# A change to a kernel

A Trainium2 kernel in raw Bass. Each change is traced through the code before it is run; then its result is given, and at the end why.

## The reference

~~~python
import numpy as np
import jax
import jax.numpy as jnp
def _softmax(x, axis=-1):
    return jax.nn.softmax(x, axis=axis)
def _gelu(x):
    return jax.nn.gelu(x, approximate=True)
def _silu(x):
    return jax.nn.silu(x)
def _sigmoid(x):
    return jax.nn.sigmoid(x)
def _layernorm(x, axis=-1, eps=1e-05):
    m = jnp.mean(x, axis=axis, keepdims=True)
    v = jnp.var(x, axis=axis, keepdims=True)
    return (x - m) / jnp.sqrt(v + eps)
def _scatter_add(tgt, idx, src, axis=0):
    return tgt.at[idx].add(src)
def _segment_sum(src, seg, n):
    return jax.ops.segment_sum(src, seg, n)
kernel_name = 'mk_adj_resnorm_d1_adj_r2_a5696c'
def setup_inputs(seed: int=0):
    np.random.seed(seed)
    _w = jnp.asarray
    def _rec_inputs():
        import jax
        import jax.numpy as jnp
        _gk = jax.random.key(seed)
        x = -0.0005207 + 1.001 * jax.random.normal(jax.random.fold_in(_gk, 1), (4096, 128), jnp.float32)
        _a = jax.random.bernoulli(jax.random.fold_in(_gk, 2), 0.000488281, (4096, 4096))
        _a = jnp.logical_or(_a, jnp.swapaxes(_a, -1, -2))
        _a = jnp.logical_or(_a, jnp.eye(4096, dtype=bool))
        _af = _a.astype(jnp.float32)
        _af = _af * jax.random.uniform(jax.random.fold_in(_gk, 3), (4096, 4096), jnp.float32, 0.05, 5.41998)
        adj = _af
        return (x, adj)
    x, adj = _rec_inputs()
    def _L0_gnn_setup():
        import jax, jax.numpy as jnp
        import numpy as np
        N = 4096
        C = 128
        key = jax.random.key(seed)
        k1, k2, k3 = jax.random.split(key, 3)
        x = jax.random.normal(k1, (N, C), dtype=jnp.float32)
        evals = jax.random.uniform(k2, (N,), dtype=jnp.float32)
        evecs = jax.random.normal(k3, (N, N), dtype=jnp.float32)
        t = jnp.ones((1,), dtype=jnp.float32)
        return {'x': x, 'evals': evals, 'evecs': evecs, 't': t}
    _L0_gnn_all = _L0_gnn_setup()
    _L0_gnn_in = {k: v for k, v in _L0_gnn_all.items() if k in ('evals', 't')}
    del _L0_gnn_all
    return {'x': x, 'adj': adj, 'L0_gnn_evals': _L0_gnn_in['evals'], 'L0_gnn_t': _L0_gnn_in['t']}
def reference(x, adj, L0_gnn_evals, L0_gnn_t):
    import jax
    import jax.numpy as jnp
    def _L0_gnn_ref(x, evals, evecs, t):
        import jax, jax.numpy as jnp
        import numpy as np
        N = 4096
        C = 128
        t_eff = jnp.clip(t[0], 1e-08, None)
        x_spec = jnp.einsum('nk,nc->kc', evecs, x)
        coefs = jnp.exp(-evals * t_eff)[:, None]
        out = jnp.einsum('nk,kc->nc', evecs, coefs * x_spec)
        return out
    x = _layernorm(x + _L0_gnn_ref(x, L0_gnn_evals, adj, L0_gnn_t), axis=-1)
    return x
_drawn_inputs = setup_inputs
def setup_inputs(seed=0):
    import zlib
    import numpy as np
    out = dict(_drawn_inputs(seed))
    spreads = {}
    factors = {}
    for name, (base, spread) in spreads.items():
        noise = np.random.default_rng([zlib.crc32(name.encode()), seed]).standard_normal(out[name].shape)
        drawn = base * np.exp(spread * noise) if base else spread * noise
        out[name] = jnp.asarray(drawn.astype(out[name].dtype))
    for name, factor in factors.items():
        out[name] = (out[name] * factor).astype(out[name].dtype)
    return out
~~~

## The kernel

This version passes the check below.

~~~python
from contextlib import ExitStack
import concourse.bass as bass
from concourse import mybir
F32 = mybir.dt.float32
F32R = mybir.dt.float32r
ALU = mybir.AluOpType
ACT = mybir.ActivationFunctionType
P = 128
Q = 32
W = 512
U = W // P
BUFFERS = 4
KEPT = 8
PASSING = 2
TURN = 16
EPS = 1e-5
T_MIN = 1e-8
def heat_layernorm(nc: bass.Bass, x: bass.AP, adj: bass.AP, evals: bass.AP, t: bass.AP, out: bass.AP):
    N, C = x.shape
    G = N // W
    B = N // W
    GROUPS = B * G
    TILES = GROUPS * U
    LAG = G + 1
    KT = N // P
    TURNS = (GROUPS - LAG) // TURN
    TT = TURN * U
    LEAD = LAG * U
    TAIL = TILES - LEAD
    assert C == P and N % W == 0 and TURN == 2 * G == 2 * KEPT and B % 2 == 0 and LAG % 2 == 1
    def rows(a, g):
        if g % 2 == 0:
            return a.rearrange("(g p u) c -> g p u c", p=P, u=U)[g]
        return a.rearrange("(g u p) c -> g p u c", p=P, u=U)[g]
    adj_by_quadrant = adj.rearrange("(g m r) k -> g r m k", r=Q, m=W // Q)
    with ExitStack() as ctx:
        def sb(name, shape, dt=F32):
            return ctx.enter_context(nc.sbuf_tensor(name, shape, dt))
        def sem(name):
            return ctx.enter_context(nc.semaphore(name))
        kept = sb("kept", [P, KEPT, U, W])
        passing = sb("passing", [P, PASSING, U, W])
        again = sb("again", [P, PASSING, W // Q, P])
        x_hi = sb("x_hi", [P, G, U, C], F32R)
        x_lo = sb("x_lo", [P, G, U, C], F32R)
        acc = sb("acc", [P, G, W])
        a_hi = sb("a_hi", [P, BUFFERS, W], F32R)
        a_lo = sb("a_lo", [P, BUFFERS, W], F32R)
        at_hi = sb("at_hi", [P, BUFFERS, W], F32R)
        at_lo = sb("at_lo", [P, BUFFERS, W], F32R)
        y_sb = sb("y_sb", [P, 2, W])
        s_hi = sb("s_hi", [P, 2, 2, U, C], F32R)
        s_lo = sb("s_lo", [P, 2, 2, U, C], F32R)
        ident = sb("ident", [P, P])
        evals_sb = sb("evals_sb", [KT, 2, P])
        t_sb = sb("t_sb", [KT, 1])
        neg_t = sb("neg_t", [KT, 1])
        coef_rows = sb("coef_rows", [KT, 2, P])
        coef = sb("coef", [P, 2, KT])
        eps_sb = sb("eps_sb", [P, 1])
        stats = sb("stats", [P, U, 6])
        mean_var = sb("mean_var", [P, 2, U, 2])
        std = sb("std", [P, 2, U])
        rstd = sb("rstd", [P, 2, U])
        shift = sb("shift", [P, 2, U])
        y_ps = ctx.enter_context(nc.psum_tensor("y_ps", [P, 2, W], F32))
        o_ps = ctx.enter_context(nc.psum_tensor("o_ps", [P, 2, W], F32))
        at_ps = ctx.enter_context(nc.psum_tensor("at_ps", [P, U, W], F32))
        x_loaded = [sem(f"x_loaded{g}") for g in range(G)]
        kept_loaded = [sem(f"kept_loaded{k}") for k in range(KEPT)]
        passing_loaded = [sem(f"passing_loaded{k}") for k in range(PASSING)]
        again_loaded = [sem(f"again_loaded{k}") for k in range(PASSING)]
        spectrum_loaded = sem("spectrum_loaded")
        out_stored = sem("out_stored")
        ident_zeroed = sem("ident_zeroed")
        ident_ready = sem("ident_ready")
        t_ready = sem("t_ready")
        eps_ready = sem("eps_ready")
        coef_rows_ready = sem("coef_rows_ready")
        coef_transposed = sem("coef_transposed")
        coef_ready = sem("coef_ready")
        x_hi_ready = sem("x_hi_ready")
        x_lo_ready = sem("x_lo_ready")
        x_transposed = sem("x_transposed")
        a_hi_ready = sem("a_hi_ready")
        a_lo_ready_dve = sem("a_lo_ready_dve")
        a_lo_ready_pool = sem("a_lo_ready_pool")
        first_done = sem("first_done")
        at_transposed = sem("at_transposed")
        at_turned = sem("at_turned")
        at_hi_ready = sem("at_hi_ready")
        at_lo_ready_dve = sem("at_lo_ready_dve")
        at_lo_ready_pool = sem("at_lo_ready_pool")
        second_done = sem("second_done")
        acc_written = sem("acc_written")
        y_copied = sem("y_copied")
        y_transposed = sem("y_transposed")
        s_scaled = sem("s_scaled")
        s_hi_ready = sem("s_hi_ready")
        s_ready = sem("s_ready")
        rows_transposed = sem("rows_transposed")
        stats_ready = sem("stats_ready")
        mean_var_ready = sem("mean_var_ready")
        std_ready = sem("std_ready")
        rstd_ready = sem("rstd_ready")
        shift_ready = sem("shift_ready")
        rows_ready = sem("rows_ready")
        def adj_tile(n):
            i = n // U
            return kept[:, i // 2 % KEPT, n % U] if i % 2 == 0 else passing[:, i // 2 % PASSING, n % U]
        def hi_order(j):
            if j * U <= TAIL:
                return [[j * U + u] for u in range(U)]
            return [[j * U + u, (j + 1) * U + u] if j % 2 == 0 else [] for u in range(U)]
        def hi_count(m):
            if m < TAIL + U:
                return m + 1
            return m // (2 * U) * (2 * U) + 2 * (m % U) + 1 + odd(m)
        def own(m):
            return m // U // 2 * U + m % U + 1
        def odd(m):
            return m // U % 2 == 1
        def on_pool(m):
            return m >= TAIL and odd(m)
        def pool_count(m):
            return sum(on_pool(k) for k in range(TAIL, m + 1))
        def turned_tile(m):
            return passing[:, (m // U // 2 + 1) % PASSING, m % U]
        def at_tile(m):
            return turned_tile(m) if on_pool(m) else at_ps[:, m % U]
        def at_hi_tile(m):
            return (a_hi if m >= TAIL and (m - TAIL) // BUFFERS % 2 == 0 else at_hi)[:, m % BUFFERS]
        def at_lo_tile(m):
            return (a_lo if m >= TAIL and (m - TAIL) // BUFFERS % 2 == 0 else at_lo)[:, m % BUFFERS]
        def finished(i):
            return i - LAG - 1 - (GROUPS - G)
        def s_made(i):
            return [(i // G - 1, i % G)] if i % G < 2 and G <= i <= GROUPS + 1 else []
        out_rows = [kept[:, 0:2].rearrange("p k u w -> p (k u) w")[:, g] for g in range(G)]
        block = ctx.enter_context(nc.Block())
        @block.sync
        def _(sp):
            def load_kept(i, turn=0):
                sp.dma_start(kept[:, i // 2 % KEPT], rows(adj, i % G)[:, :, bass.ts(turn * 2 + i // G, W)]
                             ).then_inc(kept_loaded[i // 2 % KEPT], 16)
            def load_passing(i, turn=0):
                sp.dma_start(passing[:, i // 2 % PASSING], rows(adj, i % G)[:, :, bass.ts(turn * 2 + i // G, W)]
                             ).then_inc(passing_loaded[i // 2 % PASSING], 16)
            def load_again(j, turn=0):
                for b in range(U):
                    columns = bass.ds(turn * (2 * W) + (j // G * W + b * P), P)
                    sp.dma_start(again[b * Q:(b + 1) * Q, j // 2 % PASSING], adj_by_quadrant[j % G, :, :, columns]
                                 ).then_inc(again_loaded[j // 2 % PASSING], 16)
            def step(i, turn=0):
                j = i - LAG
                if i % 2 == 1:
                    if 0 <= j and i + 7 < GROUPS:
                        sp.wait_ge(at_transposed, turn * (TT // 2) + own(j * U + U - 1))
                        load_kept(i + 7, turn)
                    if i + 4 < GROUPS:
                        sp.wait_ge(first_done, turn * TT + (i + 1) * U)
                        load_passing(i + 4, turn)
                elif 0 <= j and j + 4 < GROUPS:
                    sp.wait_ge(at_turned, turn * (TT // 2) + own(j * U + U - 1))
                    load_again(j + 4, turn)
            for i in range(LAG + 6):
                if i < G:
                    sp.dma_start(acc[:, i].rearrange("p (u c) -> p u c", u=U), rows(x, i)).then_inc(x_loaded[i], 16)
                if i % 2 == 0:
                    load_kept(i)
                elif i < 4:
                    load_passing(i)
                elif i <= LAG + 2:
                    step(i - 4)
                if i == LAG + 1:
                    load_again(1)
                if i == LAG + 3:
                    load_again(3)
            with sp.Fori(0, TURNS) as turn:
                for i in range(LAG, LAG + TURN):
                    step(i, turn)
            for i in range(LAG + TURNS * TURN, GROUPS + LAG):
                step(i)
            for g in range(G):
                sp.wait_ge(rows_ready, U * (g + 1))
                sp.dma_start(rows(out, g), out_rows[g].rearrange("p (u c) -> p u c", u=U)).then_inc(out_stored, 16)
            sp.wait_ge(out_stored, 16 * G)
        @block.gpsimd
        def _(pool):
            pool.memset(ident[:], 0.0).then_inc(ident_zeroed, 1)
            pool.wait_ge(ident_zeroed, 1)
            pool.affine_select(out=ident[:], in_=ident[:], compare_op=ALU.not_equal, fill=1.0, base=0,
                               pattern=[[-1, P]], channel_multiplier=1).then_inc(ident_ready, 1)
            pool.dma_start(evals_sb[:, 0], evals.rearrange("(k p) -> k p", p=P)).then_inc(spectrum_loaded, 16)
            for b in range(B):
                pool.dma_start(evals_sb[b * U:(b + 1) * U, 1].rearrange("k (b c) -> k b c", c=Q),
                              evals[b * W:(b + 1) * W].rearrange("(b k c) -> k b c", k=U, c=Q)
                              ).then_inc(spectrum_loaded, 16)
            pool.dma_start(t_sb[:], t.rearrange("(a b) -> a b", a=1).to_broadcast([KT, 1])).then_inc(spectrum_loaded, 16)
            def split_low(n, turn=0):
                pool.wait_ge(a_hi_ready, turn * TT + (n + 1))
                pool.tensor_tensor(a_lo[:, n % BUFFERS], adj_tile(n), a_hi[:, n % BUFFERS].bitcast(F32),
                                   ALU.subtract).then_inc(a_lo_ready_pool, 1)
            with pool.Fori(0, TURNS) as turn:
                for n in range(LEAD, LEAD + TT):
                    split_low(n, turn)
            for n in range(LEAD + TURNS * TT, TILES):
                split_low(n)
            for m in range(TAIL, TILES):
                if on_pool(m):
                    pool.wait_ge(at_hi_ready, hi_count(m))
                    pool.tensor_tensor(at_lo_tile(m), turned_tile(m), at_hi_tile(m).bitcast(F32),
                                       ALU.subtract).then_inc(at_lo_ready_pool, 1)
        @block.scalar
        def _(act):
            def split_x_high(g):
                act.wait_ge(x_loaded[g], 16)
                act.activation(x_hi[:, g], acc[:, g].rearrange("p (u c) -> p u c", u=U), ACT.Copy).then_inc(x_hi_ready, 1)
            def split_high(n, turn=0):
                i = n // U
                if n % U == 0 and i % 2 == 0:
                    act.wait_ge(kept_loaded[i // 2 % KEPT], turn * 16 + 16 * (i // 2 // KEPT + 1))
                if n % U == 0 and i % 2 == 1:
                    act.wait_ge(passing_loaded[i // 2 % PASSING],
                                turn * (16 * TURN // 2 // PASSING) + 16 * (i // 2 // PASSING + 1))
                if n >= BUFFERS:
                    act.wait_ge(first_done, turn * TT + (n + 1 - BUFFERS))
                act.activation(a_hi[:, n % BUFFERS], adj_tile(n), ACT.Copy).then_inc(a_hi_ready, 1)
            def split_high_transposed(m, turn=0):
                if odd(m):
                    act.wait_ge(at_turned, turn * (TT // 2) + own(m))
                    act.wait_ge(second_done, turn * TT + (m + 1 - (2 * BUFFERS if m >= TAIL else BUFFERS)))
                else:
                    act.wait_ge(at_transposed, turn * (TT // 2) + own(m))
                if TAIL <= m < TAIL + BUFFERS:
                    act.wait_ge(first_done, m + 1 - TAIL + TILES - BUFFERS)
                act.activation(at_hi_tile(m), at_tile(m), ACT.Copy).then_inc(at_hi_ready, 1)
            def copy_y(b, turn=0):
                act.wait_ge(first_done, turn * TT + G * U * (b + 1))
                if b >= 1:
                    act.wait_ge(s_ready, turn * 4 + 2 * b)
                act.activation(y_sb[:, 0], y_ps[:, b % 2], ACT.Copy).then_inc(y_copied, 1)
                act.activation(y_sb[:, 1].rearrange("p (k b c) -> p k b c", k=U, c=Q),
                               y_ps[:, b % 2].rearrange("p (b k c) -> p k b c", k=U, c=Q), ACT.Copy).then_inc(y_copied, 1)
            def split_s_high(b, order, turn=0):
                act.wait_ge(s_scaled, turn * 4 + (2 * b + order + 1))
                if b >= 2:
                    act.wait_ge(second_done, turn * TT + G * U * (b - 1))
                act.activation(s_hi[:, b % 2, order], y_sb[:, order].rearrange("p (u c) -> p u c", u=U), ACT.Copy).then_inc(s_hi_ready, 1)
            def deviation(g):
                act.wait_ge(mean_var_ready, g + 1)
                if g >= 2:
                    act.wait_ge(rstd_ready, g - 1)
                act.activation(std[:, g % 2], mean_var[:, g % 2, :, 1], ACT.Sqrt, bias=eps_sb[:]).then_inc(std_ready, 1)
            def normalise(g, u):
                act.wait_ge(shift_ready, g + 1)
                act.activation(out_rows[g][:, u * C:(u + 1) * C], y_ps[:, g % 2, u * C:(u + 1) * C], ACT.Identity,
                               scale=rstd[:, g % 2, u:u + 1], bias=shift[:, g % 2, u:u + 1]).then_inc(rows_ready, 1)
            def step(i, turn=0):
                j = i - LAG
                for u in range(U):
                    if i < GROUPS:
                        split_high(i * U + u, turn)
                    if u == 2 and i + 1 < G:
                        split_x_high(i + 1)
                    for b, order in s_made(i):
                        if order == 0 and u == 2:
                            copy_y(b, turn)
                    if j >= 0:
                        for m in hi_order(j)[u]:
                            split_high_transposed(m, turn)
                    for b, order in s_made(i - 1):
                        if u == 1:
                            split_s_high(b, order, turn)
                    if u == 1 and finished(i) >= 1:
                        deviation(finished(i) - 1)
                    if u == 3 and finished(i) >= 1:
                        normalise(finished(i) - 1, 0)
                    if u < 3 and finished(i) >= 2:
                        normalise(finished(i) - 2, u + 1)
            split_x_high(0)
            for g in range(G):
                step(g)
                act.wait_ge(x_transposed, g + 1)
                act.wait_ge(x_lo_ready, g + 1)
                act.activation(acc[:, g], at_ps[:, g % U], ACT.Copy).then_inc(acc_written, 1)
                if g == G - 2:
                    act.wait_ge(spectrum_loaded, 16 * (B + 2))
                    act.wait_ge(t_ready, 1)
                    act.activation(coef_rows[:], evals_sb[:], ACT.Exp, scale=neg_t[:]).then_inc(coef_rows_ready, 1)
            step(G)
            with act.Fori(0, TURNS) as turn:
                for i in range(LAG, LAG + TURN):
                    step(i, turn)
            act.wait_ge(eps_ready, 1)
            for i in range(LAG + TURNS * TURN, GROUPS + LAG):
                step(i)
            for u in range(1, U):
                normalise(G - 3, u)
            for g in (G - 2, G - 1):
                deviation(g)
                for u in range(U):
                    normalise(g, u)
        @block.vector
        def _(dve):
            dve.memset(eps_sb[:], EPS).then_inc(eps_ready, 1)
            def split_low(n):
                dve.wait_ge(a_hi_ready, n + 1)
                dve.tensor_tensor(a_lo[:, n % BUFFERS], adj_tile(n), a_hi[:, n % BUFFERS].bitcast(F32),
                                  ALU.subtract).then_inc(a_lo_ready_dve, 1)
            def split_x_low(g):
                dve.wait_ge(x_hi_ready, g + 1)
                dve.tensor_tensor(x_lo[:, g], acc[:, g].rearrange("p (u c) -> p u c", u=U),
                                  x_hi[:, g].bitcast(F32), ALU.subtract).then_inc(x_lo_ready, 1)
            def turn_tile(m, turn=0):
                j = m // U
                if m % U == 0:
                    dve.wait_ge(again_loaded[j // 2 % PASSING],
                                turn * (16 * U * TURN // 2 // PASSING) + 16 * U * (j // 2 // PASSING + 1))
                if not on_pool(m):
                    dve.wait_ge(at_lo_ready_dve, turn * TT + (m - U + 1))
                elif m < TAIL + 4 * U:
                    dve.wait_ge(first_done, TILES - (2 * U if m < TAIL + 2 * U else 0))
                else:
                    dve.wait_ge(at_lo_ready_pool, pool_count(m - 4 * U))
                k = m % U
                dve.transpose(at_tile(m).rearrange("p (m r) -> p m r", r=Q),
                              again[:, j // 2 % PASSING, :, k * Q:(k + 1) * Q]).then_inc(at_turned, 1)
            def split_low_transposed(m, turn=0):
                dve.wait_ge(at_hi_ready, turn * TT + hi_count(m))
                dve.tensor_tensor(at_lo_tile(m), at_tile(m),
                                  at_hi_tile(m).bitcast(F32), ALU.subtract).then_inc(at_lo_ready_dve, 1)
            def accumulate(j, turn=0):
                dve.wait_ge(second_done, turn * TT + U * (j + 1))
                dve.tensor_tensor(acc[:, j % G], o_ps[:, j % 2], acc[:, j % G], ALU.add).then_inc(acc_written, 1)
            def scale_s(b, order, turn=0):
                dve.wait_ge(y_transposed, turn * 4 + (2 * b + order + 1))
                c = coef[:, order, bass.ds(turn * (2 * U) + b * U, U)].unsqueeze(2).to_broadcast([P, U, C])
                dve.tensor_tensor(y_sb[:, order].rearrange("p (u c) -> p u c", u=U),
                                  y_ps[:, b % 2].rearrange("p (u c) -> p u c", u=U), c, ALU.mult).then_inc(s_scaled, 1)
            def split_s_low(b, order, turn=0):
                dve.wait_ge(s_hi_ready, turn * 4 + (2 * b + order + 1))
                dve.tensor_tensor(s_lo[:, b % 2, order], y_sb[:, order].rearrange("p (u c) -> p u c", u=U),
                                  s_hi[:, b % 2, order].bitcast(F32), ALU.subtract).then_inc(s_ready, 1)
            def statistics(g):
                dve.wait_ge(rows_transposed, g + 1)
                for u in range(U):
                    dve.bn_stats(stats[:, u], y_ps[:, g % 2, u * C:(u + 1) * C]).then_inc(stats_ready, 1)
                dve.wait_ge(stats_ready, U * (g + 1))
                if g >= 2:
                    dve.wait_ge(std_ready, g - 1)
                for u in range(U):
                    last = dve.bn_aggr(mean_var[:, g % 2, u], stats[:, u])
                last.then_inc(mean_var_ready, 1)
            def shift_and_scale(g):
                dve.wait_ge(std_ready, g + 1)
                if g >= 2:
                    dve.wait_ge(rows_ready, U * (g - 1))
                dve.reciprocal(rstd[:, g % 2], std[:, g % 2]).then_inc(rstd_ready, 1)
                dve.wait_ge(rstd_ready, g + 1)
                dve.scalar_tensor_tensor(shift[:, g % 2], mean_var[:, g % 2, :, 0], -1.0, rstd[:, g % 2],
                                         ALU.mult, ALU.mult).then_inc(shift_ready, 1)
            def tile_step(i, u, turn=0):
                j = i - LAG
                m = j * U + u
                for b, order in s_made(i):
                    if u == 3:
                        scale_s(b, order, turn)
                for b, order in s_made(i - 1):
                    if u == 0:
                        split_s_low(b, order, turn)
                if u == 0 and finished(i) >= 1:
                    shift_and_scale(finished(i) - 1)
                if u == 3 and finished(i) >= 0:
                    statistics(finished(i))
                ahead = 4 if m + 4 < TAIL + U else 8
                if j >= 0 and m + ahead < TILES and odd(m + ahead):
                    turn_tile(m + ahead, turn)
                if j >= 0 and m + 2 < TILES and not on_pool(m + 2):
                    split_low_transposed(m + 2, turn)
            def step(i, turn=0):
                for u in range(1, U):
                    tile_step(i, u, turn)
                tile_step(i + 1, 0, turn)
                if i >= LAG:
                    accumulate(i - LAG, turn)
            split_x_low(0)
            for n in range(LEAD):
                split_low(n)
                if n % U == 2 and n // U + 1 < G:
                    split_x_low(n // U + 1)
                if n == (G - 2) * U:
                    dve.wait_ge(spectrum_loaded, 16 * (B + 2))
                    dve.tensor_scalar(neg_t[:], t_sb[:], T_MIN, -1.0, ALU.max, ALU.mult).then_inc(t_ready, 1)
                if n == (G - 1) * U:
                    dve.wait_ge(coef_transposed, 1)
                    dve.tensor_copy(coef[:].rearrange("p o k -> p (o k)"), o_ps[:, 0, 0:2 * KT]).then_inc(coef_ready, 1)
            dve.wait_ge(coef_ready, 1)
            for u in range(U):
                tile_step(G, u)
            split_low_transposed(0)
            split_low_transposed(1)
            tile_step(LAG, 0)
            with dve.Fori(0, TURNS) as turn:
                for i in range(LAG, LAG + TURN):
                    step(i, turn)
            for i in range(LAG + TURNS * TURN, GROUPS + LAG):
                step(i)
            statistics(G - 1)
            shift_and_scale(G - 1)
        @block.tensor
        def _(pe):
            pe.wait_ge(ident_ready, 1)
            def transpose_tiles(m):
                for u in range(U):
                    last = pe.transpose(at_ps[:, m % U, u * P:(u + 1) * P],
                                        kept[:, m // U // 2 % KEPT, u, m % U * P:(m % U + 1) * P], ident[:])
                last.then_inc(at_transposed, 1)
            def first_product(n, turn=0):
                i, y = n // U, y_ps[:, n // U // G % 2]
                g, u = i % G, n % U
                first, end = g == 0 and u == 0, g == G - 1 and u == U - 1
                hi, lo = a_hi[:, n % BUFFERS], a_lo[:, n % BUFFERS]
                pe.wait_ge(a_hi_ready, turn * TT + (n + 1))
                if first and i // G >= 2:
                    pe.wait_ge(s_scaled, turn * 4 + 2 * (i // G - 1))
                pe.matmul(y, x_hi[:, g, u], hi, start=first, stop=False)
                pe.matmul(y, x_lo[:, g, u], hi, start=False, stop=False)
                if n < LEAD:
                    pe.wait_ge(a_lo_ready_dve, n + 1)
                else:
                    pe.wait_ge(a_lo_ready_pool, turn * TT + (n + 1 - LEAD))
                pe.matmul(y, x_hi[:, g, u], lo, start=False, stop=end).then_inc(first_done, 1)
            def second_product(m, turn=0):
                j, k, o = m // U, m % U, o_ps[:, m // U % 2]
                s_h, s_l = s_hi[:, j // G % 2, j % 2, k], s_lo[:, j // G % 2, j % 2, k]
                hi, lo = at_hi_tile(m), at_lo_tile(m)
                if k == 0:
                    if j % G < 2:
                        pe.wait_ge(s_ready, turn * 4 + (2 * (j // G) + j % G + 1))
                    pe.wait_ge(acc_written, turn * TURN + (G + j - 1))
                pe.wait_ge(at_hi_ready, turn * TT + hi_count(m))
                pe.matmul(o, s_h, hi, start=k == 0, stop=False)
                pe.matmul(o, s_l, hi, start=False, stop=False)
                if on_pool(m):
                    pe.wait_ge(at_lo_ready_pool, pool_count(m))
                elif m >= TAIL:
                    pe.wait_ge(at_lo_ready_dve, m + 1 - pool_count(m))
                else:
                    pe.wait_ge(at_lo_ready_dve, turn * TT + (m + 1))
                pe.matmul(o, s_h, lo, start=False, stop=k == U - 1).then_inc(second_done, 1)
            def transpose_y(b, order, turn=0):
                pe.wait_ge(y_copied, turn * 4 + 2 * (b + 1))
                if order == 1:
                    pe.wait_ge(s_scaled, turn * 4 + (2 * b + 1))
                for k in range(U):
                    last = pe.transpose(y_ps[:, b % 2, k * C:(k + 1) * C], y_sb[:, order, k * P:(k + 1) * P], ident[:])
                last.then_inc(y_transposed, 1)
            def transpose_rows(g):
                pe.wait_ge(acc_written, GROUPS + g + 1)
                if g >= 2:
                    pe.wait_ge(rows_ready, U * (g - 1))
                for u in range(U):
                    last = pe.transpose(y_ps[:, g % 2, u * C:(u + 1) * C], acc[:, g, u * P:(u + 1) * P], ident[:])
                last.then_inc(rows_transposed, 1)
            def transpose_x(g):
                pe.wait_ge(x_loaded[g], 16)
                if g >= U:
                    pe.wait_ge(acc_written, g - U + 1)
                for u in range(U):
                    last = pe.transpose(at_ps[:, g % U, u * P:(u + 1) * P], acc[:, g, u * C:(u + 1) * C], ident[:])
                last.then_inc(x_transposed, 1)
            def step(i, turn=0):
                j = i - LAG
                for u in range(U):
                    m = j * U + u
                    if j >= 0 and m + 3 < TILES and not odd(m + 3):
                        transpose_tiles(m + 3)
                    if i < GROUPS:
                        first_product(i * U + u, turn)
                    if u == 2 and i + 1 < G:
                        transpose_x(i + 1)
                    for b, order in s_made(i):
                        if u == 1:
                            transpose_y(b, order, turn)
                    if j >= 0:
                        second_product(m, turn)
                    if u == 1 and finished(i) >= 0:
                        transpose_rows(finished(i))
            transpose_x(0)
            for g in range(G):
                pe.wait_ge(x_lo_ready, g + 1)
                step(g)
                if g == G - 2:
                    pe.wait_ge(coef_rows_ready, 1)
                    for order in range(2):
                        last = pe.transpose(o_ps[:, 0, order * KT:(order + 1) * KT], coef_rows[:, order],
                                            ident[0:KT, 0:KT])
                    last.then_inc(coef_transposed, 1)
            step(G)
            pe.wait_ge(acc_written, G)
            for m in range(3):
                transpose_tiles(m)
            with pe.Fori(0, TURNS) as turn:
                for i in range(LAG, LAG + TURN):
                    step(i, turn)
            for i in range(LAG + TURNS * TURN, GROUPS + LAG):
                step(i)
            transpose_rows(G - 1)
def kernel(x, adj, L0_gnn_evals, L0_gnn_t):
    import numpy as np
    from concourse import bacc
    from concourse.bass_utils import run_bass_kernel_spmd
    nc = bacc.Bacc("TRN2", target_bir_lowering=False, num_devices=1)
    given = {"x": x, "adj": adj, "evals": L0_gnn_evals, "t": L0_gnn_t}
    arrays = {name: np.ascontiguousarray(a) for name, a in given.items()}
    ins = [nc.dram_tensor(name, a.shape, mybir.dt.from_np(a.dtype), kind="ExternalInput").ap()
           for name, a in arrays.items()]
    out = nc.dram_tensor("out", arrays["x"].shape, F32, kind="ExternalOutput").ap()
    heat_layernorm(nc, *ins, out)
    return run_bass_kernel_spmd(nc, [arrays], core_ids=[0]).results[0]["out"]
~~~

## The check

Each version is built for the chip and then run in the instruction-level simulator with its race detector on. The run must end, and the outputs must be finite and agree with the reference within bounds. A version can fail by a data race, a semaphore race, a deadlock, NaN or inf, wrong values, a read of memory that it has not written, or a refusal by the build. The simulator fills memory that was never written with NaN and refuses most reads of bytes that still belong to an earlier tile. The race detector takes semaphore waits and drains, with what follows from them, as order. Queue order serves between TensorE's matmuls and transposes, except in the row-tile case below; on another engine it does not order a compute instruction's write after an earlier compute instruction's read, whatever the distance. It also counts as data races, when nothing orders them, two engines on one PSUM bank and 32-partition quadrant, reads included; two matmuls from different row tiles of one tiling mode into one bank and quadrant; and two Pool instructions in which different Q7 cores both read or both write the same 16 partitions, the cores being counted from each operand's start partition. A wait on an engine's compute instruction covers its earlier compute instructions. Most reads of SBUF or PSUM bytes last written under another tensor's name are refused, padding included.

## Change 1, to the kernel above

~~~diff
--- before.py
+++ after.py
@@ -105,6 +105,7 @@
         rstd_ready = sem("rstd_ready")
         shift_ready = sem("shift_ready")
         rows_ready = sem("rows_ready")
+        rows_ready_dve = sem("rows_ready_dve")
         def adj_tile(n):
             i = n // U
             return kept[:, i // 2 % KEPT, n % U] if i % 2 == 0 else passing[:, i // 2 % PASSING, n % U]
@@ -181,10 +182,15 @@
                     step(i, turn)
             for i in range(LAG + TURNS * TURN, GROUPS + LAG):
                 step(i)
-            for g in range(G):
+            for g in range(G - 1):
                 sp.wait_ge(rows_ready, U * (g + 1))
                 sp.dma_start(rows(out, g), out_rows[g].rearrange("p (u c) -> p u c", u=U)).then_inc(out_stored, 16)
-            sp.wait_ge(out_stored, 16 * G)
+            last_rows = out_rows[G - 1].rearrange("p (u c) -> p u c", u=U)
+            sp.wait_ge(rows_ready, U * G - U // 2)
+            sp.dma_start(rows(out, G - 1)[:, :U // 2], last_rows[:, :U // 2]).then_inc(out_stored, 16)
+            sp.wait_ge(rows_ready_dve, U // 2)
+            sp.dma_start(rows(out, G - 1)[:, U // 2:], last_rows[:, U // 2:]).then_inc(out_stored, 16)
+            sp.wait_ge(out_stored, 16 * (G + 1))
         @block.gpsimd
         def _(pool):
             pool.memset(ident[:], 0.0).then_inc(ident_zeroed, 1)
@@ -299,7 +305,7 @@
                 normalise(G - 3, u)
             for g in (G - 2, G - 1):
                 deviation(g)
-                for u in range(U):
+                for u in range(U if g < G - 1 else U // 2):
                     normalise(g, u)
         @block.vector
         def _(dve):
@@ -381,7 +387,8 @@
             def step(i, turn=0):
                 for u in range(1, U):
                     tile_step(i, u, turn)
-                tile_step(i + 1, 0, turn)
+                if i < GROUPS + LAG - 1:
+                    tile_step(i + 1, 0, turn)
                 if i >= LAG:
                     accumulate(i - LAG, turn)
             split_x_low(0)
@@ -406,8 +413,14 @@
                     step(i, turn)
             for i in range(LAG + TURNS * TURN, GROUPS + LAG):
                 step(i)
+            tile_step(GROUPS + LAG, 0)
             statistics(G - 1)
             shift_and_scale(G - 1)
+            dve.wait_ge(shift_ready, G)
+            for u in range(U // 2, U):
+                dve.tensor_scalar(out_rows[G - 1][:, u * C:(u + 1) * C], y_ps[:, (G - 1) % 2, u * C:(u + 1) * C],
+                                  rstd[:, (G - 1) % 2, u:u + 1], shift[:, (G - 1) % 2, u:u + 1],
+                                  ALU.mult, ALU.add).then_inc(rows_ready_dve, 1)
         @block.tensor
         def _(pe):
             pe.wait_ge(ident_ready, 1)
~~~

### Trace

1. The hunks, in order.
- Hunk 1 adds the semaphore `rows_ready_dve`.
- Hunk 2 (SP): the store loop runs to `G - 1`. The last group goes out in two DMAs, `[:, :2]` after `rows_ready` and `[:, 2:]` after `rows_ready_dve`. The final wait becomes `16 * (G + 1)`. It touches `out`, `out_rows[7]` and `out_stored`.
- Hunk 3 (ACT): `normalise(7, u)` runs for u = 0, 1 only. It touches `y_ps[:, 1]`, `out_rows[7]` and the total of `rows_ready`.
- Hunk 4 (DVE): `step` skips `tile_step(i + 1, 0)` for the last i.
- Hunk 5 (DVE): that `tile_step` is issued after the loop. After `shift_and_scale(7)` come a wait on `shift_ready` and two `tensor_scalar` instructions from `y_ps[:, 1]` into `out_rows[7]`.

2. Constants. N = 4096, C = 128, U = 4, G = B = 8, GROUPS = 64, TILES = 256, LAG = 9, TURNS = 55 // 16 = 3, TAIL = 220. The loop covers i = 9..56 and the static tail `range(57, 73)` covers 57..72. `finished(i)` = i − 9 − 1 − 56 = i − 66.

3. Hunk 4. Does the guard `i < 72` change any other trip? Inside the `Fori`, i is a Python value 9..24, so the guard holds. In the tail it holds for 57..71 and fails only at i = 72. The new order at i = 72 is tile steps u = 1..3, `accumulate(63)`, then `tile_step(73, 0)`.

4. What does `tile_step(73, 0)` contain? j = 64, m = 256. `s_made(73)` and `s_made(72)` are empty because both exceed GROUPS + 1 = 65. `finished(73)` = 7, so `shift_and_scale(6)` is issued. `m + ahead` and `m + 2` are at least 256, so no tile work follows. The hunk only swaps `accumulate(63)` and `shift_and_scale(6)`.

5. Can the swap deadlock? `accumulate(63)` waits `second_done >= 256`. The last `second_product` calls need `at_hi_ready` from ACT.
- `hi_order(63)`: 252 > 220 and j is odd, so the lists are empty. Tiles 248..255 are split in ACT's step 71 (j = 62).
- ACT's step 72 holds `deviation(5)`, `normalise(4, ·)` and `normalise(5, 0)`. These need `shift_ready >= 6`, from `shift_and_scale(5)` in `tile_step(72, 0)`, which DVE still issues in step 71.
- PE's step 72 holds `transpose_rows(6)`, waiting `acc_written >= 71` (8 + 63, that is `accumulate(62)`) and `rows_ready >= 20`.

None of these needs `shift_ready >= 7`, so `accumulate(63)` can start. It writes `acc[:, 7]` and reads `o_ps[:, 1]`, while `shift_and_scale(6)` touches slot 0 of `rstd` and `shift`. The two share no bytes.

6. Hunk 3, the count of `rows_ready`. Groups 0..6 give 28 and group 7 gives 2, a total of 30. The waiters are:
- SP at 4, 8, …, 28, then `U * G - U // 2` = 30.
- `transpose_rows(7)` at `U * (g - 1)` = 24.
- `shift_and_scale(7)` at 24.

Every value is reachable and ACT is the only incrementer. `rows_ready_dve` gets two increments from DVE and one wait at 2.

7. Hunk 2, shapes. g = 7 is odd, so `rows(out, 7)` is `(g u p) c -> g p u c` at index 7, shape [128, 4, 128]. Each half is [128, 2, 128] with contiguous runs of 128 fp32. The DRAM halves are rows 3584..3839 and 3840..4095, which are disjoint. The first DMA reads columns 0..255 of `out_rows[7]` after 30, the second reads columns 256..511 after `rows_ready_dve >= 2`. There are 7 + 2 = 9 stores and the wait is 16 · 9 = 144. The Trainium skill, "DMA: Bandwidth & Descriptors", warns about partial counts on a semaphore shared by DMAs in flight. The only wait here is for the full sum.

8. Hunk 5, operands. `tensor_scalar` has one tensor input from PSUM, two fp32 [128, 1] pointer scalars in SBUF and an fp32 SBUF output. DVE may read PSUM and both scalars share a dtype. The result is y · rstd + shift, with shift = −mean · rstd, which equals ACT's `Identity` form. `shift[:, 1]` and `rstd[:, 1]` are written by DVE itself. `dve.wait_ge(shift_ready, G)` covers the shift write, and the earlier `wait_ge(rstd_ready, 8)` covers the reciprocal.

9. Who wrote `y_ps[:, 1]`? `transpose_rows(7)` did, and `statistics(7)` waits `rows_transposed >= 8` earlier on DVE, so the data is there.

10. The destination. `out_rows[7]` is `kept[:, 1, 3]`, since (k u) index 7 is k = 1, u = 3. Slot 1 last held group i = 50 (25 % 8 = 1). Its readers were ACT's and Pool's splits, covered by `first_done`, and PE's `transpose_tiles` for j = 50. All precede, through PE's waits and queue order, `rows_transposed >= 8`. DVE writes columns 256..511 and ACT columns 0..255 under the same tensor name, so the SBUF writes do not overlap.

11. Are the two readers of `y_ps[:, 1]` ordered? `y_ps` is [128, 2, 512] fp32, so each slot is 2 KiB per partition, one bank. Group 7 uses slot 7 % 2 = 1.
- ACT: `normalise(7, 0)` and `normalise(7, 1)` run `act.wait_ge(shift_ready, g + 1)` with value 8, then read columns 0..127 and 128..255 on all 128 partitions.
- DVE: `dve.wait_ge(shift_ready, G)` with value 8, then reads columns 256..383 and 384..511 on all 128 partitions.

Both engines are released by the same increment, the one on the `scalar_tensor_tensor` of `shift_and_scale(7)`.

12. Is there a wait from one side on the other? DVE's last wait on `rows_ready` is 24, which covers `normalise` up to group 5. Its wait `std_ready >= 8` covers `deviation(7)` and ACT's earlier instructions, which include group 6 but not `normalise(7, ·)`, issued later. ACT never waits on `rows_ready_dve`, and `shift_ready >= 8` covers only DVE instructions before the new ones. SP waits on both semaphores, but only afterwards, and it feeds nothing back. The four reads are therefore unordered across the two engines.

13. Do disjoint columns help? The check counts two engines on one PSUM bank and 32-partition quadrant as a data race, reads included. The Trainium skill, "PSUM — Partial Sum Buffer", states that a ScalarE read against a VectorE read in one bank and quadrant raises a collision even at disjoint columns. Here all four quadrants of the bank are shared. In the earlier version DVE's last reads of that bank were the `bn_stats` of `statistics(7)`, ordered before ACT by `shift_ready`. The new reads come after that increment.

14. Weighing. The counts, shapes, operands and the reorder of steps 3 to 10 close. One fault stands: ACT's `normalise(7, 0..1)` and DVE's new `tensor_scalar` pair read the bank of `y_ps[:, 1]` with no wait between them. The missing order does not depend on the schedule, and nothing found fails earlier in the run. The forecast is a data race, a PSUM bank conflict at the very end of the kernel.

Verdict before the run: it fails with a data race (chance of passing: 3 in 100).

### Result

The version failed with a data race.

~~~text
PsumBankConflict: PSUM bank conflict (core 0): Activation READ(y_ps) and the earlier DVE READ(y_ps) both use PSUM bank 1, partitions 0-31, and nothing orders them: the earlier instruction is DVE instruction #589 and engine Activation is only synchronized with DVE instructions through #587.
Prior Instruction I-2725 : DVE TensorScalarPtr out=[dt.float32@kept_set+3968:[[16384, 128], [1, 128]]] in=[dt.float32@y_ps_set+896:[[1024, 128], [1, 128]], dt.float32@rstd_set+7:[[8, 128], [1, 1]], dt.float32@shift_set+7:[[8, 128], [1, 1]]] op0=AluOpType.mult reverse0=False op1=AluOpType.add reverse1=False apply_transpose=False is_tensor_scalar_addr=False is_scalar_tensor_tensor=False is_tensor_tensor_scan=False negate_second_output=False  update:S[rows_ready_dve]++1
Current Instruction I-1855 : ACT Activation wait:S[shift_ready]>=8 out=[dt.float32@kept_set+3584:[[16384, 128], [1, 128]]] in=[dt.float32@y_ps_set+512:[[1024, 128], [1, 128]], dt.float32@shift_set+4:[[8, 128], [1, 1]], dt.float32@rstd_set+4:[[8, 128], [1, 1]], 0] func=ActivationFunctionType.Identity  update:S[rows_ready]++1
~~~

## Trying a fix

Steps 12 and 13 found this. DVE #589 is the `tensor_scalar` for u = 3 (`y_ps_set+896`); Activation, synchronized only through #587, reads `y_ps_set+512` in `normalise(7, 0)`. A separate bank for DVE's half keeps the engines parallel, where a wait between them would serialize them.

~~~diff
--- before.py
+++ after.py
@@ -139,4 +139,8 @@
             return [(i // G - 1, i % G)] if i % G < 2 and G <= i <= GROUPS + 1 else []
         out_rows = [kept[:, 0:2].rearrange("p k u w -> p (k u) w")[:, g] for g in range(G)]
+        def rows_ps(g, u):
+            if g == G - 1 and u >= U // 2:
+                return o_ps[:, 0, u * C:(u + 1) * C]
+            return y_ps[:, g % 2, u * C:(u + 1) * C]
         block = ctx.enter_context(nc.Block())
         @block.sync
@@ -352,5 +356,5 @@
                 dve.wait_ge(rows_transposed, g + 1)
                 for u in range(U):
-                    dve.bn_stats(stats[:, u], y_ps[:, g % 2, u * C:(u + 1) * C]).then_inc(stats_ready, 1)
+                    dve.bn_stats(stats[:, u], rows_ps(g, u)).then_inc(stats_ready, 1)
                 dve.wait_ge(stats_ready, U * (g + 1))
                 if g >= 2:
@@ -419,5 +423,5 @@
             dve.wait_ge(shift_ready, G)
             for u in range(U // 2, U):
-                dve.tensor_scalar(out_rows[G - 1][:, u * C:(u + 1) * C], y_ps[:, (G - 1) % 2, u * C:(u + 1) * C],
+                dve.tensor_scalar(out_rows[G - 1][:, u * C:(u + 1) * C], rows_ps(G - 1, u),
                                   rstd[:, (G - 1) % 2, u:u + 1], shift[:, (G - 1) % 2, u:u + 1],
                                   ALU.mult, ALU.add).then_inc(rows_ready_dve, 1)
@@ -475,5 +479,5 @@
                     pe.wait_ge(rows_ready, U * (g - 1))
                 for u in range(U):
-                    last = pe.transpose(y_ps[:, g % 2, u * C:(u + 1) * C], acc[:, g, u * P:(u + 1) * P], ident[:])
+                    last = pe.transpose(rows_ps(g, u), acc[:, g, u * P:(u + 1) * P], ident[:])
                 last.then_inc(rows_transposed, 1)
             def transpose_x(g):
~~~

DVE's last two reads move to the bank of `o_ps[:, 0]`, which ACT never reads. That bank is free: its last reader is `accumulate(62)`, and `transpose_rows(7)` waits `acc_written >= 72`, which covers `accumulate(63)`. No count and no PSUM total changes. `statistics(7)` reads both banks before `shift_ready` releases ACT. The remaining risk is a second fault in the split stores or in DVE's writes to `kept`, but steps 7 and 10 close those. Chance of passing: 93 in 100.

The patched version passed the check.

The run confirms that the cause was right and that no second fault stood behind it in this check; a chip was not tried. The patch cures the fault: it adds no wait and leaves ACT's and DVE's halves unordered, now in different banks. It gives up no part of the change, only half a bank of `o_ps` that is idle by then. The edits passed together, so none is proven alone. The code shows no other place to mend.

## Why change 1 failed

The rule stands in the check and in the Trainium skill, "PSUM — Partial Sum Buffer": two engines may not use one bank and 32-partition quadrant at once, reads included. Before the change, `shift_ready` protected these lines, because DVE's last reads of the bank, the `bn_stats`, preceded its increment.

A chip would be harmed if the reads overlap in time, which their common release makes likely: the same page reports status 1004 and wrong data for colliding readers.

The trace in hindsight. Steps 11 to 13 decided it and hold.

Step 5 is false in one phrase: "These need `shift_ready >= 6`". Only `normalise(5, 0)` waits for 6; `normalise(4, ·)` waits for 5, and `deviation(5)` waits `mean_var_ready >= 6` and `rstd_ready >= 4`. Its conclusion of no deadlock holds, and the patched version, which keeps the reorder of hunks 4 and 5, ran to its end. The bank that the patch uses was free because `transpose_rows(7)` already waits `acc_written >= 72`, which is 8 + 64 and so covers `accumulate(63)`.

Step 6's list of waiters on `rows_ready` is incomplete: `transpose_rows(g)` and `shift_and_scale(g)` for g = 2 to 6 also wait on it, at `U * (g - 1)`, that is 4 to 20. Its conclusion that every value is reachable holds.

To carry over. When the evacuation of a PSUM tile is split between ScalarE and VectorE, work out the bank and quadrants of each half. If they coincide, disjoint columns do not help: a wait must order the two reads, or the halves must sit in different banks or in different quadrants.
